# A change to a kernel

A Trainium2 kernel in raw Bass. Each change is traced through the code before it is run; then its result is given, and at the end why.

## The inputs

From the reference program:

~~~python
kernel_name = 'mk_audio_tower_d1_tok_audfeat256_r4_e2b839'
~~~

The reference program's inputs, by name, type and shape:

~~~text
x: float32 [64, 1, 10240]
L0_tok_conv0_w: float32 [128, 1, 10]
L0_tok_conv0_b: float32 [128]
L0_tok_conv1_w: float32 [128, 128, 8]
L0_tok_conv1_b: float32 [128]
L0_tok_conv2_w: float32 [128, 128, 4]
L0_tok_conv2_b: float32 [128]
L0_tok_conv3_w: float32 [128, 128, 4]
L0_tok_conv3_b: float32 [128]
L0_tok_n0_w: float32 [128]
L0_tok_n0_b: float32 [128]
L0_tok_n1_w: float32 [128]
L0_tok_n1_b: float32 [128]
L0_tok_n2_w: float32 [128]
L0_tok_n2_b: float32 [128]
L0_tok_n3_w: float32 [128]
L0_tok_n3_b: float32 [128]
L0_tok_n4_w: float32 [128]
L0_tok_n4_b: float32 [128]
L0_tok_mlp_w1: float32 [128, 512]
L0_tok_mlp_b1: float32 [512]
L0_tok_mlp_w2: float32 [512, 512]
L0_tok_mlp_b2: float32 [512]
L0_tok_mlp_w3: float32 [512, 1]
L0_tok_mlp_b3: float32 [1]
L0_attn_Wq: float32 [64, 64]
L0_attn_bq: float32 [64]
L0_attn_Wk: float32 [64, 64]
L0_attn_bk: float32 [64]
L0_attn_Wv: float32 [64, 64]
L0_attn_bv: float32 [64]
L0_ffn_route_id: int32 [64]
L0_ffn_Wi: float32 [128, 64]
L0_ffn_bi: float32 [128]
L0_ffn_Wr: float32 [2, 16, 128, 128]
L0_ffn_br: float32 [2, 16, 128]
L0_ffn_Ws: float32 [2, 1, 128, 128]
L0_ffn_bs: float32 [2, 1, 128]
L0_ffn_Wo: float32 [64, 128]
L0_ffn_bo: float32 [64]
~~~

## The kernel

This version passes the check below. Parts that the changes do not touch are left out, as marked.

~~~python
import math
from contextlib import ExitStack
import concourse.bass as bass
from concourse import mybir
F32 = mybir.dt.float32
F32R = mybir.dt.float32r
BF16 = mybir.dt.bfloat16
I32 = mybir.dt.int32
ALU = mybir.AluOpType
ACT = mybir.ActivationFunctionType
AX = mybir.AxisListType
P = 128
B = 64
# ... lines 14 to 19 left out
GS = 4
NG = B // GS
# ... lines 22 to 24 left out
NSETS = B // SET
# ... lines 26 to 38 left out
DM = 512
KC = DM // P
LSTEP = 32
LROWS = LSTEP * (KC - 1) + 1
# ... lines 43 to 53 left out
def conv_tiles(g):
    return ([(1, s) for s in range(4)] if g < NG else []) + ([(3, 0)] if 0 <= g - 2 < NG else []) + \
        ([(2, 0), (2, 1)] if 0 <= g - 1 < NG else [])
def norm_tiles(g):
    return ([(2, 0), (2, 1)] if 0 <= g - 2 < NG else []) + \
        ([(1, s) for s in range(4)] if 0 <= g - 1 < NG else []) + ([(3, 0)] if 0 <= g - 3 < NG else [])
# ... lines 60 to 63 left out
LAST = NG + 2
# ... lines 65 to 70 left out
def convs_before(g):
    return before(g, conv_tiles, 2)
# ... lines 73 to 83 left out
def each_iteration(eng, step, before_last=None):
    for g in range(LAST + 1):
        if g == LAST and before_last:
# ... lines 87 to 90 left out
def has(g, what):
    if not isinstance(g, int):
        return True
    return {"conv1": g < NG, "conv2": 0 <= g - 1 < NG, "conv3": 0 <= g - 2 < NG, "next": g + 1 < NG,
            "batch": 0 <= g - 1 and g <= LAST}[what]
def tiles_of(g, tiles, full):
    return tiles(g) if isinstance(g, int) else full
BASE = (("F", [P, B * T3], F32), ("cols", [P, NCOLS], F32), ("ident", [P, P], F32),
        ("bc", [P, 3], F32))
BOTH_FIRST = (("W1", [P, 2, DM], F32R), ("raw", [P, (KC + 1) * DM], F32), ("wc1", [P, 2, 8, P], F32R),
# ... lines 101 to 120 left out
TAIL_EARLY_SECOND = (("wx", [P, 2, NE, EW], F32), ("wsh", [P, 2, EW], F32), ("wattn", [P, 3, P], F32),
                     ("bv", [P, 2, P], F32), ("bo", [P, D], F32), ("wi", [P, P], F32), ("wo", [P, D], F32),
                     ("LG", [B, KC, T3], F32), ("csT", [P, B, 2], F32), ("WM", [P, SLOTS, GS, D], F32),
                     ("FT", [P, W, GS, P], F32), ("st", [P, SLOTS, 3, GS, 6], F32), ("mv", [P, SLOTS, 3, GS, 2], F32),
                     ("sd", [P, SLOTS, 3, 2, GS], F32), ("Xn", [P, SLOTS, 2, P], F32), ("H0", [P, SLOTS, GS, D], F32),
                     ("Xa", [P, SLOTS, 2, GS, D], F32), ("imp", [B, T3], F32), ("impn", [B, T3], F32),
                     ("ones", [B, T3], F32), ("steps_between", [P, GS, 2, D], F32), ("cs_less_n", [P, 2 * GS, D + 1], F32),
                     ("cs", [B, T3 + 1], F32), ("isum", [B, 2], F32), ("iota", [P, D + 1], F32), ("route", [1, B], I32),
                     ("b3", [B, 1], F32), ("power", [P, GS], F32))
def row_bytes(table):
    return sum(math.prod(shape[1:]) * (2 if dt == BF16 else 4) for _, shape, dt in table)
def buffers(nc, base):
    sb = {}
    def lay(at, table):
        for name, shape, dt in table:
            sb[name] = at.enter_context(nc.sbuf_tensor(name, shape, dt))
# ... lines 137 to 163 left out
def pull(steps, n):
    for _ in range(n):
        next(steps, None)
# ... lines 167 to 217 left out
class Signals:
    def __init__(self, nc, ctx):
# ... lines 220 to 228 left out
        self.w2_high = sem("w2_high")
# ... lines 230 to 254 left out
        self.mlp_in = sem("mlp_in")
        self.psetup = sem("psetup")
        self.r_in = [sem(f"r_in{i}") for i in range(RSLOTS)]
        self.conv0_done = sem("conv0_done")
# ... lines 259 to 264 left out
        self.y_done = sem("y_done")
# ... lines 266 to 322 left out
def convolutions(nc, a, sb, s, bank):
# ... lines 324 to 333 left out
    ones_out, wsetup, mlp_in, psetup, r_in, conv0_done = s.ones_out, s.wsetup, s.mlp_in, s.psetup, s.r_in, s.conv0_done
    h0_high, h0_low, h0_pads, conv1_done, conv2_done = s.h0_high, s.h0_low, s.h0_pads, s.conv1_done, s.conv2_done
    conv3_done, y_done, var_done, vs_done, iv_done = s.conv3_done, s.y_done, s.var_done, s.vs_done, s.iv_done
    rs_done, roots_out, wide_in, n_done, relu_done = s.rs_done, s.roots_out, s.wide_in, s.n_done, s.relu_done
    ah_done, al_done, a_pads = s.ah_done, s.al_done, s.a_pads
    raw1, raw2 = raw_weights(sb["raw"])
    W2, z_gelu = second_weights(R), s.z_gelu
    scratch = nc.dram_tensor("scratch", (2 * NTAP, B * T0), F32, kind="Internal").ap()
# ... lines 342 to 346 left out
        at = square_of(tile, par)
# ... lines 348 to 364 left out
    def sync(sp):
# ... lines 366 to 400 left out
        def step(g, par):
# ... lines 402 to 408 left out
            if g == NSETS * SET_GROUPS - SET_GROUPS:
                rows_stored(sp, NSETS - 1)
                for dst, name in ((raw1, "mlp1"), (raw2, "mlp2")):
                    sp.dma_start(dst, a[name]).then_inc(mlp_in, 16)
            rows(0)
            if has(g, "batch"):
# ... lines 415 to 425 left out
    def gpsimd(pool):
        nc.gpsimd.memset(R[:, :, :].bitcast(F32), 1.0).then_inc(ones_out, 1)
        pool.wait_ge(ones_out, 1)
        def low(m):
            pool.wait_ge(high_ready, m + 1)
            at = row_slot(m)
            nc.gpsimd.tensor_tensor(at[:, 1, :], ps[:, m % 3, :], at[:, 0, :].bitcast(F32), ALU.subtract).then_inc(low_ready, 1)
        for m in range(NTAP):
            low(m)
        def load(clip):
            slot = clip % RSLOTS
            if clip % SET == 0:
                rows_stored(pool, clip // SET)
            if clip >= RSLOTS:
                pool.wait_ge(conv0_done, 4 * (clip - RSLOTS) + 4)
            src = scratch[:, clip * T0:(clip + 1) * T0]
            pool.dma_start(R[0:2 * NTAP, slot, :], src).then_inc(r_in[slot], 16)
            pool.dma_start(R[2 * NTAP:TAPROWS, slot, :], src[0:NTAP, :]).then_inc(r_in[slot], 16)
        for clip in range(RSLOTS):
            load(clip)
        def borders0(clip, slot):
            first = (clip + RSLOTS) % SET == 0
            if clip + RSLOTS < B and not first:
                load(clip + RSLOTS)
            waits_behind(pool, x_in, 16, (h0_low, clip * 4 + 4), (conv1_done, clip - 1))
            t = A0[:, slot]
            for (r, c), (r1, c1) in (((2, 0), (2, 1)), ((3, 0), (1, 1)), ((0, T1 + 1), (2, T1)), ((1, T1 + 1), (1, T1))):
                nc.gpsimd.tensor_copy(t[:, :, r, c:c + 1], t[:, :, r1, c1:c1 + 1].bitcast(F32))\
                    .then_inc(h0_pads, 1)
            if clip + RSLOTS < B and first:
                load(clip + RSLOTS)
        def borders(g, n, tile):
            level, s = tile
            if level == 3:
                return
            waits_behind(pool, x_in, 16, (al_done, splits_before(g) + n + 1))
            buf, w, c = (A1, T2, slice(s, s + 1)) if level == 1 else (A2, T3, slice(2 * s, 2 * s + 2))
            nc.gpsimd.tensor_copy(buf[:, :, 1, c, 0:1], buf[:, :, 1, c, 1:2].bitcast(F32)).then_inc(a_pads, 1)
            nc.gpsimd.tensor_copy(buf[:, :, 0, c, w + 1:w + 2], buf[:, :, 0, c, w:w + 1].bitcast(F32))\
                .then_inc(a_pads, 1)
        borders0(0, 0)
        def step(g, par):
            norms = tiles_of(g, norm_tiles, FULLN)
            for m in rows_at(g, 0):
                low(m)
            if has(g, "conv1"):
                for t in range(3):
# ... lines 473 to 478 stand in the diff
                low(m)
            if has(g, "next"):
                borders0(g * 4 + 4, 0)
        each_iteration(pool, step)
    def scalar(act, ahead_steps):
        last = TAPROWS
        for dst, src in ((cols[:, :], a["cols"]), (ident[:, :], a["ident"]),
                         (w0[0:last + 1], a["w0"][0:last + 1]), (w0[last + 1:RROWS], a["w0"][last:last + 1]),
                         (w0k[0:last + 1], a["w0k"][0:last + 1]), (w0k[last + 1:RROWS], a["w0k"][last:last + 1])):
            act.dma_start(dst, src).then_inc(const_in, 16)
        act.wait_ge(gram_steps, 3)
        nc.scalar.activation(Gs[:, :], bank[5][0:NTAP, 0:NTAP], ACT.Copy).then_inc(gram_act, 1)
        act.wait_ge(tg_clear, 1)
        act.wait_ge(gram_act, 1)
        for t in range(1, BLK, 2):
            act.dma_start(TG[STR0 * t:STR0 * t + K0, t, :], Gs[0:K0, :]).then_inc(tg_in, 16)
        def turned_out(j):
            act.wait_ge(turned, j + 1)
            until(act, quad_done, j - 1)
            src = bank[j % 2] if j < NSTEP else bank[7]
            nc.scalar.activation(XT0[0:BW, j % 2, :], src[0:BW, 0:SBLK * P], ACT.Copy).then_inc(xt0_ready, 1)
        def high(m):
            act.wait_ge(scaled, m + 1)
            if row_times(m):
                act.wait_ge(row_out(m), 16 * row_times(m))
            nc.scalar.activation(row_slot(m)[:, 0, :], ps[:, m % 3, :], ACT.Copy).then_inc(high_ready, 1)
        def roots(group):
            act.wait_ge(inv_ready, group + 1)
            nc.scalar.activation(rstd0[:, :], var0[:, :], ACT.Sqrt).then_inc(rstd_ready, 1)
        for j in range(NSTEP):
            turned_out(j)
        roots(0)
        for m in range(NTAP):
            high(m)
        def relu0(clip, slot, r):
            act.wait_ge(conv0_done, clip * 4 + (r + 1))
            until(act, conv1_done, clip - 1)
            nc.scalar.activation(A0[:, slot, 0, r, 1:T1 + 1], P0[r][:, :], ACT.Relu).then_inc(h0_high, 1)
        def centre(g, par, n, tile):
            level, s = tile
            src = conv_bank(g, n)
            done, count = {1: (conv1_done, g * 4 + (s + 1)), 2: (conv2_done, (g - 1) * 2 + (s + 1)),
                           3: (conv3_done, g - 1)}[level]
            act.wait_ge(done, count)
            until(act, n_done, norms_before(g))
            bias = bc[:, level - 1:level]
            nc.scalar.activation(sums_of(par, tile), src[:, :], ACT.Identity, bias=bias)
            until(act, var_done, g - 1 if tile == (1, 0) else g)
            nc.scalar.activation(squares_of(par, tile), src[:, :], ACT.Square, bias=bias).then_inc(y_done, 1)
        def relu(g, par, n, tile):
            level, s = tile
            at = norms_before(g) + n
            slot = n % NRING
            act.wait_ge(n_done, at + 1)
            src = N[:, slot, :]
            if level == 3:
                dst = F[:, bass.ds((g - 3) * (GS * T3), GS * T3)]
            elif level == 1:
                src = src.rearrange("p (q r) -> p r q", r=2)
                dst = AF[:, slot, :].rearrange("p (r q) -> p r q", r=2)
            else:
                src = src.rearrange("p (s q r) -> p r s q", r=2, s=2)
                dst = AF[:, slot, :].rearrange("p (r s q) -> p r s q", r=2, s=2)
            if level != 3:
# ... lines 543 to 553 stand in the diff
            act.wait_ge(iv_done, g * 4)
            until(act, n_done, norms_before(g))
            nc.scalar.activation(rs[:, :], iv[:, :], ACT.Sqrt).then_inc(rs_done, 1)
        act.wait_ge(psetup, 1)
        for r in range(4):
            relu0(0, 0, r)
        def step(g, par):
            tiles = tiles_of(g, conv_tiles, FULL)
            norms = tiles_of(g, norm_tiles, FULLN)
            conv1 = has(g, "conv1")
            for m in rows_at(g, 0):
                high(m)
            if conv1:
                for t in range(3):
                    for r in range(4):
                        relu0(g * 4 + (t + 1), (t + 1) % 2, r)
                        if r == 1 and t == 1 and has(g, "batch"):
                            batch_roots(g)
                        if (t, r) in ((1, 0), (2, 1)):
                            for m in rows_at(g, t):
                                high(m)
                        if r == 2 and step_at(g, t):
                            turned_out(step_at(g, t))
                    if t == 1 and root_at(g):
                        roots(root_at(g))
                    if t == 2:
                        for m in rows_at(g, 3):
                            high(m)
                    centre(g, par, t, tiles[t])
            else:
                pull(ahead_steps, 3)
                batch_roots(g)
            relus = [lambda n=n: relu(g, par, n, norms[n]) for n in range(len(norms))]
# ... lines 587 to 604 stand in the diff
                order.insert(min(2, len(relus)), lambda: turned_out(step_at(g, 3)))
            for work in order:
                work()
            for m in rows_at(g, 4):
                high(m)
        each_iteration(act, step)
    def vector(dve, ahead_steps):
        count = [0]
        def chain(ins):
            count[0] += 1
            ins.then_inc(wsetup, 1)
            dve.wait_ge(wsetup, count[0])
        nc.vector.memset(onesC[:, :], 1.0 / P).then_inc(ones_set, 1)
        nc.vector.memset(XT0[ONES:ONES + 32, :, :], 1.0)
        nc.vector.memset(TG[:, :, :], 0.0).then_inc(tg_clear, 1)
        dve.wait_ge(c0_in, 16)
        dve.wait_ge(gram_steps, 1)
        nc.vector.tensor_tensor(c0c[:, :], c0[:, :], bank[4][:, 0:NTAP], ALU.subtract).then_inc(gram_steps, 1)
        dve.wait_ge(const_in, 96)
        chain(nc.vector.tensor_reduce(w0m[:, 0:1], w0[:, 0, :], AX.X, ALU.add))
        chain(nc.vector.tensor_scalar(w0m[:, 1:2], w0m[:, 0:1], w0k[:, 0:1], 1.0 / P, ALU.mult, ALU.mult))
        chain(nc.vector.tensor_scalar(w0t[:, 0, :], w0[:, 0, :], w0m[:, 1:2], None, ALU.subtract))
        chain(nc.vector.tensor_tensor(w0t[:, 0, :], w0t[:, 0, :], w0[:, 1, :], ALU.mult))
        chain(nc.vector.tensor_copy(w0p[:, :], w0t[:, 0, :]))
        chain(nc.vector.tensor_tensor(w0t[:, 1, :], w0t[:, 0, :], w0p[:, :].bitcast(F32), ALU.subtract))
        chain(nc.vector.tensor_reduce(part0[:, 0:1], ident[0:RROWS, 2 * NTAP:TAPROWS], AX.X, ALU.add))
        chain(nc.vector.tensor_tensor(part0[:, 1:2], part0[:, 0:1], ident[0:RROWS, RROWS - 1:RROWS], ALU.add))
        chain(nc.vector.tensor_scalar(part0[:, 2:3], part0[:, 1:2], -1.0, 1.0, ALU.mult, ALU.add))
        chain(nc.vector.tensor_scalar(w0t[:, 0, :], w0p[:, :].bitcast(F32), part0[:, 2:3], None, ALU.mult))
        chain(nc.vector.memset(W0[:, :].bitcast(F32), 0.0))
        chain(nc.vector.scalar_tensor_tensor(W0[0:RROWS, :], w0t[:, 1, :], part0[:, 1:2], w0t[:, 0, :], ALU.mult, ALU.add))
        def quadratic(j):
            i, d = j % NSTEP, j % 2
            dve.wait_ge(quad_done, j + 1)
            z = quad_bank(j)[:, 0:STEP_T * NTAP].rearrange("p (t k) -> p t k", k=NTAP)
            nc.vector.tensor_tensor(prod[:, d, :].rearrange("p (t k) -> p t k", k=K0), z[:, :, 0:K0],
                                    patches(xs, i), ALU.mult).then_inc(prod_done, 1)
            dve.wait_ge(prod_done, j + 1)
            nc.vector.tensor_reduce(red[:, d, :], prod[:, d, :].rearrange("p (t k) -> p t k", k=K0), AX.X,
                                    ALU.add).then_inc(red_done, 1)
            dve.wait_ge(red_done, j + 1)
            nc.vector.tensor_tensor(var0[:, i * STEP_T:(i + 1) * STEP_T], red[:, d, :], z[:, :, K0], ALU.add)\
                .then_inc(var_ready, 1)
        def scale(m):
# ... lines 649 to 669 left out
        pull(inverse(0), 2)
# ... lines 671 to 690 left out
        pull(split_taps(wc1, 0), 5)
# ... lines 692 to 709 left out
            dve.wait_ge(relu_done, at + 1)
            if level == 1:
                src = AF[:, slot, :].rearrange("p (r q) -> p r q", r=2)
                hi, lo = (A1[:, part, :, s, 1:T2 + 1] for part in range(2))
                until(dve, conv2_done, (g - 1) * 2)
            else:
                src = AF[:, slot, :].rearrange("p (r s q) -> p r s q", r=2, s=2)
                hi, lo = (A2[:, part, :, 2 * s:2 * s + 2, 1:T3 + 1] for part in range(2))
                until(dve, conv3_done, g - 2)
            nc.vector.tensor_copy(hi, src).then_inc(ah_done, 1)
            dve.wait_ge(ah_done, splits_before(g) + n + 1)
            nc.vector.tensor_tensor(lo, src, hi.bitcast(F32), ALU.subtract).then_inc(al_done, 1)
        for r in range(4):
            low0(0, 0, r)
        def step(g, par):
            norms = tiles_of(g, norm_tiles, FULLN)
            conv1 = has(g, "conv1")
            batch = has(g, "batch")
            between = iter(())
            if g == 0:
                between = split_taps(wc23, 8)
            elif batch:
                between = inverse_variances(g)
            for m in rows_at(g, 0):
                scale(m)
            if conv1:
                for r in range(4):
                    low0(g * 4 + 1, 1, r)
                    if not has(g, "next"):
                        if r < 2:
                            w1_part(r)
                        else:
                            pull(ahead_steps, 1)
                    if r >= 1:
                        pull(between, 1)
            pull(between, 5)
            for m in rows_at(g, 1):
                scale(m)
            inverses = inverse(root_at(g), (slice(0, CH // 2), slice(CH // 2, CH))) if root_at(g) else iter(())
            if conv1:
                for r in range(4):
                    low0(g * 4 + 2, 0, r)
                    if r == 0 and step_at(g, 0):
                        quadratic(step_at(g, 0))
# ... lines 754 to 760 stand in the diff
                    quadratic(step_at(g, 1))
                low0(g * 4 + 3, 1, 1)
                for m in rows_at(g, 2):
                    scale(m)
                low0(g * 4 + 3, 1, 2)
                low0(g * 4 + 3, 1, 3)
            for m in rows_at(g, 3):
                scale(m)
            for n in range(8):
                for part in NORM_ORDER[n]:
                    if part < len(norms):
                        normalise(g, par, part, norms[part])
                for part in SPLIT_ORDER[n]:
                    if part < len(norms):
                        split(g, par, part, norms[part])
                if n in (1, 4) and step_at(g, 2 + n // 4):
                    quadratic(step_at(g, 2 + n // 4))
                if n >= 4 and conv1:
                    if has(g, "next"):
                        low0(g * 4 + 4, 0, n - 4)
                    else:
                        w2_low_part(n - 4)
# ... lines 783 to 789 stand in the diff
            dve.wait_ge(vs_done, g)
            for part in range(4):
                c = slice(part * P, (part + 1) * P)
                nc.vector.reciprocal(iv[:, c], vs[:, c]).then_inc(iv_done, 1)
                yield
        def w1_part(part):
            dve.wait_ge(mlp_in, 32)
            if part == 0:
                nc.vector.tensor_copy(sb["W1"][:, 0], raw1).then_inc(s.w1_split, 1)
            else:
                dve.wait_ge(s.w1_split, 1)
                nc.vector.tensor_tensor(sb["W1"][:, 1], raw1, sb["W1"][:, 0].bitcast(F32), ALU.subtract).then_inc(s.w1_split, 1)
        def w2_low_part(k):
            dve.wait_ge(conv0_done, B * 4)
            dve.wait_ge(s.w2_high, k + 1)
            nc.vector.tensor_tensor(W2[:, 1, k, :], raw2[:, k, :], W2[:, 0, k, :].bitcast(F32), ALU.subtract)\
                .then_inc(s.w2_low, 1)
        each_iteration(dve, step)
    def tensor(pe, ahead_steps):
        pe.wait_ge(c0_in, 16)
        pe.wait_ge(ones_set, 1)
        nc.tensor.matmul(bank[4][:, 0:NTAP], onesC[:, :], c0[:, :], start=True, stop=True).then_inc(gram_steps, 1)
        pe.wait_ge(gram_steps, 2)
        nc.tensor.matmul(bank[5][0:NTAP, 0:NTAP], c0c[:, :], c0c[:, :], start=True, stop=True).then_inc(gram_steps, 1)
        pe.wait_ge(const_in, 96)
        nc.tensor.matmul(bank[4][:, 16:19], onesC[:, :], cols[:, CB:CB + 3], start=True, stop=True)\
            .then_inc(gram_steps, 1)
        pe.wait_ge(tg_in, 16 * (BLK + 1))
        def turn(j):
            i, d = j % NSTEP, j % 2
            pe.wait_ge(x_in, 16 * (j // NSTEP + 1))
            until(pe, *((xt0_ready, j - 1) if j < NSTEP else (var_ready, j)))
            dst = bank[d] if j < NSTEP else bank[7]
            o = i * STEP_T * STR0
            for t in range(SBLK):
                mm = nc.tensor.transpose(dst[0:BW, t * P:(t + 1) * P],
                                         xs[:, o + t * BLK * STR0:o + t * BLK * STR0 + BW], ident[:, :])
            mm.then_inc(turned, 1)
        def quad(j):
            pe.wait_ge(xt0_ready, j + 1)
            if j < NSTEP:
                until(pe, var_ready, j - 1)
            for t in range(SBLK):
                c = slice(t * BLK * NTAP, (t + 1) * BLK * NTAP)
                mm = nc.tensor.matmul(quad_bank(j)[:, c], XT0[0:BW + 1, j % 2, t * P:(t + 1) * P],
# ... lines 835 to 841 left out
        def conv0(clip, r, slot):
# ... lines 843 to 846 left out
            nc.tensor.matmul(P0[r][:, :], W0[:, :], R[:, slot, :].rearrange("p (e r q) -> p r e q", e=CHUNKS, r=4)[:, r], start=True, stop=True)\
                .then_inc(conv0_done, 1)
        def conv1(g, s, fill):
            clip = g * 4 + s
            until(pe, y_done, left_before(g, s))
# ... lines 852 to 869 left out
        def conv_small(g, level, s, fill, done):
# ... lines 871 to 875 left out
            until(pe, y_done, left_before(g, at))
# ... lines 877 to 894 left out
            conv_small(g, 2, s, fill, splits_before(g) + norms.index((1, 2 * s + 1)) + 1)
        def conv3(g, fill):
            norms = tiles_of(g, norm_tiles, FULLN)
            conv_small(g, 3, 0, fill, splits_before(g) + norms.index((2, 1)) + 1)
        def variances(g, par):
            tiles = tiles_of(g, conv_tiles, FULL)
            pe.wait_ge(y_done, convs_before(g + 1))
            until(pe, vs_done, g)
            begun = set()
            for tile in sorted(tiles, key=lambda t: lane_of(t)[1]):
                group, turn = lane_of(tile)
                last = tile == max((t for t in tiles if lane_of(t)[0] == group), key=lambda t: lane_of(t)[1])
                mm = nc.tensor.matmul(V[group * VROWS:(group + 1) * VROWS, :], selV[:, turn, :],
                                      squares_of(par, tile), start=group not in begun, stop=last)
                begun.add(group)
            mm.then_inc(var_done, 1)
        pe.wait_ge(psetup, 1)
        for r in range(4):
            conv0(0, r, 0)
        def step(g, par):
            tiles = tiles_of(g, conv_tiles, FULL)
            conv1_on = has(g, "conv1")
            def patch(r):
                if conv1_on and has(g, "next"):
                    conv0(g * 4 + 4, r, 0)
            def fills(s):
                f = {}
                if s == 0 and has(g, "batch"):
                    f[8] = lambda: variances(g - 1, 1 - par)
                if step_at(g, s):
                    f[14 if s < 3 else 22] = lambda: turn(step_at(g, s))
                if s and step_at(g, s - 1):
                    f[4] = lambda: quad(step_at(g, s - 1))
                if s == 3:
                    return f
                f = {**f, **{1 + 5 * r: lambda r=r: conv0(g * 4 + (s + 1), r, (s + 1) % RSLOTS) for r in range(4)}}
                return f
            in_conv3 = {4: lambda: patch(0), 9: lambda: patch(1)}
            if step_at(g, 3):
                in_conv3[6] = lambda: quad(step_at(g, 3))
            in_conv2 = {3: lambda: patch(2), 8: lambda: patch(3)}
            if conv1_on:
                conv1(g, 0, fills(0))
            if g >= NG:
# ... lines 939 to 945 stand in the diff
                conv1(g, 3, fills(3))
            if conv1_on and has(g, "next"):
                conv3(g, in_conv3) if has(g, "conv3") else [work() for work in in_conv3.values()]
                if has(g, "conv2"):
                    conv2(g, 0, in_conv2)
                    conv2(g, 1, {})
                else:
# ... lines 953 to 968 stand in the diff
                pull(ahead_steps, 4)
                conv3(g, {})
        each_iteration(pe, step)
    return Engines(sync, gpsimd, scalar, vector, tensor)
MLP_ORDER = ((2, 0), (1, 0), (1, 1), (2, 1), (1, 2), (1, 3), (2, 2), (2, 3))
PASSES = ((0, 0), (0, 1), (1, 0))
def mlp_order(i):
    return [t for t in MLP_ORDER if t[0] == 2 or i + 1 < NG]
def mlp_before(i):
    return i * 8 + KC
LOGIT_BANK = 2
def z_bank(n):
    return (0, 1, 7)[n % 3]
def bank_free(n):
    return max(n - 2, 0)
MLP_CHUNKS = mlp_before(NG - 1) + KC
class Half:
    def __init__(self, nc, ctx, i):
        self.rows = slice(i * B // 2, (i + 1) * B // 2)
        self.groups = (i + 1) * NG // 2
        self.steps, self.turned, self.ready = (
            ctx.enter_context(nc.semaphore(f"{name}{i}")) for name in ("imp_steps", "cs_turned", "csT_ready"))
def importance_add(nc, dve, half, sb, s):
    r = half.rows
    nc.vector.memset(sb["ones"][r, :], 1.0).then_inc(half.steps, 1)
    nc.vector.memset(sb["cs"][r, 0:1], 0.0).then_inc(half.steps, 1)
    for par in range(2):
        dve.wait_ge(s.logits_in[par], 16 * KC * half.groups // 2)
    nc.vector.tensor_reduce(sb["impn"][r, :], sb["LG"][r, :, :].rearrange("b k t -> b t k"), AX.X, ALU.add).then_inc(half.steps, 1)
def importance_sigmoid(nc, act, half, sb):
    act.wait_ge(half.steps, 3)
    nc.scalar.activation(sb["imp"][half.rows, :], sb["impn"][half.rows, :], ACT.Sigmoid, bias=sb["b3"][half.rows, :])\
        .then_inc(half.steps, 1)
def importance_cumulate(nc, dve, half, sb):
    imp, impn, isum, ones, cs = sb["imp"], sb["impn"], sb["isum"], sb["ones"], sb["cs"]
    r = half.rows
    dve.wait_ge(half.steps, 4)
    nc.vector.tensor_scalar(impn[r, :], imp[r, :], TEMP, None, ALU.add).then_inc(half.steps, 1)
    dve.wait_ge(half.steps, 5)
    nc.vector.tensor_reduce(isum[r, 0:1], impn[r, :], AX.X, ALU.add).then_inc(half.steps, 1)
    dve.wait_ge(half.steps, 6)
    nc.vector.reciprocal(isum[r, 1:2], isum[r, 0:1]).then_inc(half.steps, 1)
    dve.wait_ge(half.steps, 7)
    nc.vector.tensor_scalar(imp[r, :], impn[r, :], isum[r, 1:2], float(D), ALU.mult, ALU.mult).then_inc(half.steps, 1)
    dve.wait_ge(half.steps, 8)
    nc.vector.tensor_tensor_scan(cs[r, 1:T3 + 1], ones[r, :], imp[r, :], 0.0, ALU.mult, ALU.add).then_inc(half.steps, 1)
def importance_turn(nc, pe, half, sb, banks):
    r = half.rows
    pe.wait_ge(half.steps, 9)
    for k in range(2):
        nc.tensor.transpose(banks[k][:, 0:B // 2], sb["cs"][r, 1 - k:1 - k + T3], sb["ident"][r, r]).then_inc(half.turned, 1)
def importance_out(nc, act, half, sb, banks):
    act.wait_ge(half.turned, 2)
    for k in range(2):
        nc.scalar.activation(sb["csT"][:, half.rows, k], banks[k][:, 0:B // 2], ACT.Copy).then_inc(half.ready, 1)
# ... lines 1024 to 1040 left out
def importance_mlp(nc, a, sb, s, bank):
# ... lines 1042 to 1045 left out
    tail_loaded, tail_summed, conv0_done, conv1_done = s.tail_loaded, s.tail_summed, s.conv0_done, s.conv1_done
    var_done, n_done, relu_done, y_done = s.var_done, s.n_done, s.relu_done, s.y_done
    raw1, raw2 = raw_weights(raw)
    W2 = second_weights(R)
# ... lines 1050 to 1055 left out
    def first_parts(par, part, k):
        at = (part * KC + k) * DM
# ... lines 1058 to 1060 left out
    def sync(sp):
        def logit_rows_out(i):
            par, hf = i % 2, i * GS
            sp.wait_ge(logit_rows, i + 1)
            for r in range(KC):
                src = Lrow[LSTEP * r:LSTEP * r + 1, par, :].rearrange("p (b t) -> p b t", t=T3)
                sp.dma_start(LG[hf:hf + GS, r, :], src).then_inc(s.logits_in[par], 16)
        sp.wait_ge(relu_done, norms_before(LAST + 1))
# ... lines 1069 to 1076 left out
        for i in range(2, NG):
# ... lines 1078 to 1093 left out
    def scalar(act, tail_steps):
        def gelu(n, layer, k, i):
            act.wait_ge(z_sums, n + 1)
            if layer == 1:
                if i == 0:
                    act.wait_ge(var_done, NG - 1)
                    until(act, z_low, k)
                elif i == 1:
                    act.wait_ge(var_done, NG)
                    act.wait_ge(z_low, KC)
                else:
                    act.wait_ge(z_low, (i - 1) * KC + (k + 1))
                dst, b = first_layer(i, k), CM1 + k
            else:
                if i < 2:
                    act.wait_ge(n_done, norms_before(NG + i))
# ... lines 1110 to 1113 left out
        def logits(i):
            act.wait_ge(logit_sums, i + 1)
            if i < 2:
                act.wait_ge(s.w1_split, 2)
                act.wait_ge(s.w2_low, KC)
            else:
                act.wait_ge(s.logits_in[i % 2], 16 * KC * (i // 2))
            nc.scalar.activation(Lrow[:, i % 2, :], bank[LOGIT_BANK][0:LROWS, :], ACT.Copy).then_inc(logit_rows, 1)
        for k in range(KC):
            gelu(k, 1, k, 0)
            yield
        for i in range(NG):
            for j, (layer, k) in enumerate(mlp_order(i)):
# ... lines 1127 to 1134 left out
                pull(tail_steps, PRIMED["scalar"].get((i, j), 0))
                yield
        logits(NG - 1)
    def vector(dve, tail_steps):
        def split_f(i):
            if i == 1:
                dve.wait_ge(conv1_done, B)
# ... lines 1142 to 1147 left out
        def split_z(n, i, k):
            dve.wait_ge(z_gelu, n + 1)
            if i < 2:
                dve.wait_ge(conv1_done, B - 1 + i)
            hi, lo = (first_parts(i % 2, part, k) for part in range(2))
            nc.vector.tensor_copy(hi, first_layer(i, k)).then_inc(z_high, 1)
            dve.wait_ge(z_high, i * KC + (k + 1))
            nc.vector.tensor_tensor(lo, first_layer(i, k), hi.bitcast(F32), ALU.subtract).then_inc(z_low, 1)
        dve.wait_ge(relu_done, norms_before(LOOP_FROM + 1))
        part = features(0)
        nc.vector.tensor_copy(part[:, 0, :], F[:, 0:DM]).then_inc(f_high, 1)
        yield
        dve.wait_ge(f_high, 1)
        nc.vector.tensor_tensor(part[:, 1, :], F[:, 0:DM], part[:, 0, :].bitcast(F32), ALU.subtract).then_inc(f_low, 1)
        yield
        split_f(1)
        yield
        for k in range(KC):
            split_z(k, 0, k)
            yield
        for i in range(NG):
            for j, (layer, k) in enumerate(mlp_order(i)):
                if layer == 1:
                    split_z(mlp_before(i) + j, i + 1, k)
                if (i, j) == (9, 1):
                    importance_add(nc, dve, half, sb, s)
                if (i, j) == (9, 6):
                    importance_cumulate(nc, dve, half, sb)
                if j + 1 == len(mlp_order(i)) and i + 2 < NG:
                    split_f(i + 2)
                pull(tail_steps, PRIMED["vector"].get((i, j), 0))
                yield
    def tensor(pe, tail_steps):
        def piece(n, layer, k, i, kc):
            if kc == 0:
                until(pe, z_gelu, bank_free(n))
                if n == 2:
                    pe.wait_ge(s.var_ready, NSETS * NSTEP)
            depth = 1 if layer == 1 else KC
            for at, (w, x) in enumerate(PASSES):
                if layer == 1:
                    lhs, rhs = W1[:, w, k * P:(k + 1) * P], features(i % 2)[:, x, :]
                else:
                    lhs, rhs = W2[:, w, kc, k * P:(k + 1) * P], first_parts(i % 2, x, kc)
                mm = nc.tensor.matmul(bank[z_bank(n)][:, :], lhs, rhs, start=(kc == 0 and at == 0),
                                      stop=(kc == depth - 1 and at == 2))
            if kc == depth - 1:
                mm.then_inc(z_sums, 1)
# ... lines 1196 to 1202 stand in the diff
                mm = nc.tensor.matmul(bank[LOGIT_BANK][row, :], cols[:, CW3 + k:CW3 + k + 1], second_layer(i % 2, k),
                                      start=True, stop=True)
            mm.then_inc(logit_sums, 1)
        pe.wait_ge(s.w1_split, 2)
        pe.wait_ge(f_low, 1)
        for k in range(KC):
            piece(k, 1, k, 0, 0)
            yield
        pe.wait_ge(s.w2_low, KC)
        for i in range(NG):
            for j, (layer, k) in enumerate(mlp_order(i)):
                n = mlp_before(i) + j
                if j == 0:
                    pe.wait_ge(z_low, i * KC + KC)
                if (layer, k) == (1, 0):
                    pe.wait_ge(f_low, i + 2)
                depth = 1 if layer == 1 else KC
                for kc in range(depth):
                    piece(n, layer, k, i + 1 if layer == 1 else i, kc)
                    if kc + 1 == depth:
                        if j == 0 and i > 0:
                            logits(i - 1)
                        if (i, j) == (10, 0):
                            importance_turn(nc, pe, half, sb, first_banks(bank))
                        pull(tail_steps, PRIMED["tensor"].get((i, j), 0))
                    yield
        logits(NG - 1)
    return Engines(sync, gpsimd, scalar, vector, tensor)
def first_banks(bank):
    return bank[6], bank[3]
def expert_banks(bank):
    return bank[2], bank[7]
ROUNDS = NG // W
LAG = {"front": 2, "first": 1, "second": 0, "experts": -1}
def groups(k, part):
    first = (k + LAG[part]) * W
    return [q for q in range(first, first + W) if 0 <= q < NG]
def pool_attend_experts(nc, a, sb, s, bank, out):
    F, cols, ident, HF, PR, H1, mx, prob_sums = sb["F"], sb["cols"], sb["ident"], sb["HF"], sb["PR"], sb["H1"], sb["mx"], sb["prob_sums"]
    XT, QK, Vt, PT, H1b, GW, O, wx, wattn, bv = sb["XT"], sb["QK"], sb["Vt"], sb["PT"], sb["H1b"], sb["GW"], sb["O"], sb["wx"], sb["wattn"], sb["bv"]
    bo, wi, wo, WM, FT, st, mv, sd, Xn, H0 = sb["bo"], sb["wi"], sb["wo"], sb["WM"], sb["FT"], sb["st"], sb["mv"], sb["sd"], sb["Xn"], sb["H0"]
    Xa, route, power = sb["Xa"], sb["route"], sb["power"]
    constants, wm_steps, f_turned, ft_ready, pooled = s.constants, s.wm_steps, s.f_turned, s.ft_ready, s.pooled
    stats, moments, var_eps, invroot, normed, norm_turned = s.stats, s.moments, s.var_eps, s.invroot, s.normed, s.norm_turned
# ... lines 1247 to 1263 left out
    def sync(sp):
        sp.wait_ge(tail_summed, 1 + 2 * NE // SUMMED)
        sp.wait_ge(s.logit_sums, NG)
# ... lines 1267 to 1274 left out
        for q in range(NG):
            sp.wait_ge(o_ready, q + 1)
            sp.dma_start(out[q * GS:(q + 1) * GS].rearrange("b c d -> c b d"), O[:, q % S]).then_inc(stored[q % S], 16)
            if q + S < NG:
                fetch(q + S)
        for h in range(S):
            sp.wait_ge(stored[h], 16 * (NG // S))
    def gpsimd(pool):
        nc.gpsimd.memset(power[:, :], -0.5).then_inc(constants, 1)
        nc.gpsimd.memset(Vt[:, :, :, D:D + 1], 1.0).then_inc(constants, 1)
        def weights(q):
            pool.wait_ge(halves[q * GS // (B // 2)].ready, 2)
# ... lines 1287 to 1310 left out
    def scalar(act):
# ... lines 1312 to 1316 left out
        def turned(i, src, q):
            act.wait_ge(norm_turned[1 + i], q + 1)
            until(act, (qkv_done, hidden_done[0])[i], q - S + 1)
            nc.scalar.activation(XT[:, q % S, i].rearrange("p a c -> p (a c)"), src(q)[:, 0:2 * P], ACT.Copy)\
# ... lines 1321 to 1335 left out
        def probs_t(q):
            act.wait_ge(probs_turned, q + 1)
            until(act, attended, q - S + 1)
            nc.scalar.activation(PT[:, q % S], second_bank(q)[:, :].rearrange("p (b c) -> p b c", b=GS), ACT.Copy)\
# ... lines 1340 to 1604 left out
            for q in groups(k, "first"):
                turn_pooled(q)
                yield
            for q in groups(k, "experts"):
                hidden0(0, q)
                yield
            for q in groups(k, "experts"):
                hidden0(1, q)
                yield
            for q in groups(k, "second"):
                turn_probs(q)
                yield
            for q in groups(k, "front"):
                pool_time(q)
                yield
            for q in groups(k, "experts"):
                hidden(0, q)
                yield
            for q in groups(k, "second"):
                attend(q)
                yield
            for q in groups(k, "first"):
                turn_normed(0, first_bank, q)
                yield
            for q in groups(k, "experts"):
                hidden(1, q)
                yield
            for q in groups(k, "first"):
                queries_keys(q)
                yield
            for q in groups(k, "experts"):
                outputs(q)
                yield
            for q in groups(k, "first"):
                values(q)
                yield
            if k == 0:
                importance_turn(nc, pe, half, sb, expert_banks(bank))
    return Engines(sync, gpsimd, scalar, vector, tensor)
def second_weights(R):
    return R[:, :, :].rearrange("p w (k n) -> p w k n", k=KC)
def raw_weights(raw):
    return raw[:, 0:DM], raw[:, DM:DM + KC * DM].rearrange("p (k n) -> p k n", k=KC)
NORM_ORDER = ((0, 1), (), (2, 3), (4,), (5,), (6,), (), ())
# ... lines 1649 to 1658 stand in the diff
    return g // SET_GROUPS + 1
def step_at(g, place):
    if set_at(g) < NSETS and g % SET_GROUPS < 2:
        return set_at(g) * NSTEP + (g % SET_GROUPS) * 4 + place
    return 0
def root_at(g):
    return set_at(g) if set_at(g) < NSETS and g % SET_GROUPS == 2 else 0
def rows_at(g, place):
    if set_at(g) >= NSETS:
        return []
    return [set_at(g) * NTAP + k for k in ROWS_AT.get((g % SET_GROUPS, place), ())]
def row_of(tile):
    return {1: ROW1, 2: ROW2, 3: ROW3}[tile[0]] + tile[1]
def lane_of(tile):
    return (tile[1], 0) if tile[0] == 1 else ({(3, 0): 0, (2, 0): 1, (2, 1): 2}[tile], 1)
def square_of(tile, par):
    return NTILE * par if tile == (1, 0) else row_of(tile)
def splits_before(g):
    if isinstance(g, int):
        return sum(len([t for t in norm_tiles(i) if t[0] != 3]) for i in range(g))
    return g * 6 + (10 - 18)
def patches(xs, i):
    w = STEP_T * STR0
    first = xs[:, i * w:(i + 1) * w + STR0]
    return bass.AP(first.tensor, first.offset, [(XW, P), (STR0, STEP_T), (1, K0)])
def kernel(**x):
    import numpy as np
    import concourse.bacc as bacc
    from concourse.bass_utils import run_bass_kernel_spmd
    x = {k.replace("L0_", ""): np.asarray(v) for k, v in x.items()}
    f = np.float32
    def tap_major(w):
        return w.transpose(1, 2, 0)
    rows = np.zeros((K0ROWS, 2, P), f)
    kind = np.zeros((K0ROWS, 4), f)
    for q in range(3):
        for part in range(3):
            r = ROWS * q + NTAP * part
            rows[r:r + K0, 0] = x["tok_conv0_w"][:, 0, :].T
            rows[r + K0, 0] = x["tok_conv0_b"]
            rows[r:r + NTAP, 1] = x["tok_n0_w"]
            kind[r:r + NTAP, 0] = 1
        rows[ROWS * q + 3 * NTAP, 0] = x["tok_n0_b"]
        rows[ROWS * q + 3 * NTAP, 1] = 1
# ... lines 1703 to 1707 left out
    arrays = {
# ... lines 1709 to 1712 left out
        "cols": np.stack([x[f"tok_conv{i}_b"] for i in (1, 2, 3)] + [x[f"tok_n{i}_w"] for i in (1, 2, 3)]
                         + [x[f"tok_n{i}_b"] for i in (1, 2, 3)] + [x["tok_n4_w"], x["tok_n4_b"]]
                         + list(x["tok_mlp_b1"].reshape(KC, P)) + list(x["tok_mlp_b2"].reshape(KC, P))
                         + list(x["tok_mlp_w3"].reshape(KC, P)) + [two(x["attn_bq"]), two(x["attn_bk"]), x["ffn_bi"]], 1),
# ... lines 1717 to 1721 left out
    arrays.update({
        "mlp1": x["tok_mlp_w1"], "mlp2": x["tok_mlp_w2"].reshape(KC, P, DM).transpose(1, 0, 2),
        "b3": np.repeat(x["tok_mlp_b3"][:, None], B, 0),
# ... lines 1725 to 1735 left out
    out = nc.dram_tensor("out", (B, P, D), F32, kind="ExternalOutput").ap()
# ... lines 1737 to 1739 left out
~~~

## The check

Each version is built for the chip and then run in the instruction-level simulator with its race detector on. The run must end, and the outputs must be finite and agree with the reference within bounds. A version can fail by a data race, a semaphore race, a deadlock, NaN or inf, wrong values, a read of memory that it has not written, or a refusal by the build. The simulator fills memory that was never written with NaN and refuses most reads of bytes that still belong to an earlier tile.

## Change 1, to the kernel above

~~~diff
--- before.py
+++ after.py
@@ -473,6 +473,11 @@
                     borders0(g * 4 + (t + 1), (t + 1) % 2)
                     for m in rows_at(g, t + 1):
                         low(m)
+            if has(g, "conv1") and not has(g, "next"):
+                pool.wait_ge(mlp_in, 32)
+                pool.wait_ge(conv0_done, B * 4)
+                for k in range(KC):
+                    nc.gpsimd.tensor_copy(W2[:, 0, k, :], raw2[:, k, :]).then_inc(s.w2_high, 1)
             for n in range(len(norms)):
                 borders(g, n, norms[n])
             for m in rows_at(g, 4):
@@ -543,11 +548,6 @@
                 until(act, al_done, splits_before(g) + max(n - NRING + 1, 0))
             nc.scalar.activation(dst, src, ACT.Relu, scale=cols[:, CG + level - 1:CG + level],
                                  bias=cols[:, CN + level - 1:CN + level]).then_inc(relu_done, 1)
-        def w2_high_part(k):
-            if k == 0:
-                act.wait_ge(mlp_in, 32)
-                act.wait_ge(conv0_done, (B - 1) * 4)
-            nc.scalar.activation(W2[:, 0, k, :], raw2[:, k, :], ACT.Copy).then_inc(s.w2_high, 1)
         def gelu_ahead():
             pull(ahead_steps, 1)
         def batch_roots(g):
@@ -587,18 +587,17 @@
             centres = [lambda n=n: centre(g, par, n, tiles[n]) for n in range(3 if conv1 else 0, len(tiles))]
             ahead = []
             if conv1:
-                ahead = [lambda r=r: relu0(g * 4 + 4, 0, r) for r in range(4)] if has(g, "next") else \
-                    [lambda k=k: w2_high_part(k) for k in range(KC)]
+                ahead = [lambda r=r: relu0(g * 4 + 4, 0, r) for r in range(4)] if has(g, "next") else []
             if conv1:
                 order = relus[:4] + centres[:1] + ahead[:1] + relus[4:5] + ahead[1:2] + relus[5:6] + centres[1:2] \
                     + relus[6:] + ahead[2:] + centres[2:]
                 if not has(g, "next"):
-                    order = relus[:4] + centres[:1] + ahead[:2] + relus[4:5] + ahead[2:3] + relus[5:6] + ahead[3:] + relus[6:] \
-                        + [gelu_ahead] + centres[1:2] + [gelu_ahead] + centres[2:3] + [gelu_ahead] + centres[3:] + [gelu_ahead]
+                    order = relus[:4] + centres[:1] + relus[4:6] + [gelu_ahead] * 2 + centres[1:2] + relus[6:] + [gelu_ahead] \
+                        + centres[2:3] + [gelu_ahead] + centres[3:]
             elif g == NG:
-                order = [gelu_ahead] * 3 + relus[:5] + [gelu_ahead] + relus[5:] + centres + [gelu_ahead]
+                order = [gelu_ahead] * 4 + relus[:2] + [gelu_ahead] + relus[2:] + [gelu_ahead] + centres
             elif g == NG + 1:
-                order = [gelu_ahead] * 3 + relus[:2] + [gelu_ahead] + relus[2:] + centres + [gelu_ahead]
+                order = [gelu_ahead] * 4 + relus[:2] + [gelu_ahead] + relus[2:] + centres
             else:
                 order = [gelu_ahead] * 3 + relus
             if step_at(g, 3):
@@ -754,7 +753,7 @@
                     if r in (1, 2):
                         pull(inverses, 1)
             else:
-                pull(ahead_steps, 3)
+                pull(ahead_steps, 6 if g < LAST else 3)
             if conv1:
                 low0(g * 4 + 3, 1, 0)
                 if step_at(g, 1):
@@ -783,7 +782,7 @@
             for m in rows_at(g, 4):
                 scale(m)
             if NG - 1 <= g < LAST:
-                pull(ahead_steps, 5)
+                pull(ahead_steps, 5 if conv1 else 2)
         def inverse_variances(g):
             dve.wait_ge(var_done, g)
             nc.vector.tensor_scalar(vs[:, :], V[:, :], 1.0 / (P - 1), EPS, ALU.mult, ALU.add).then_inc(vs_done, 1)
@@ -939,7 +938,7 @@
                 pull(ahead_steps, 0 if g == NG else 2)
             if g >= NG:
                 variances(g - 1, 1 - par)
-                pull(ahead_steps, 15 if g == NG else 14)
+                pull(ahead_steps, 20 if g == NG else 18)
             if conv1_on:
                 conv1(g, 1, fills(1))
                 conv1(g, 2, fills(2))
@@ -953,16 +952,14 @@
                     for work in in_conv2.values():
                         work()
             elif conv1_on:
-                pull(ahead_steps, 2)
+                pull(ahead_steps, 3)
                 conv3(g, {})
                 conv2(g, 0, {})
                 pull(ahead_steps, 1)
                 conv2(g, 1, {})
-                pull(ahead_steps, 1)
             elif g == NG:
                 pull(ahead_steps, 4)
                 conv3(g, {})
-                pull(ahead_steps, 1)
                 conv2(g, 0, {})
                 conv2(g, 1, {})
             elif g == NG + 1:
@@ -1196,7 +1193,7 @@
         def logits(i):
             pe.wait_ge(z_gelu, mlp_before(i) + mlp_order(i).index((2, KC - 1)) + 1)
             if i == 0:
-                pe.wait_ge(y_done, convs_before(NG + 1))
+                pe.wait_ge(y_done, FIRST_WIDE)
             until(pe, logit_rows, i)
             for k in range(KC):
                 row = slice(LSTEP * k, LSTEP * k + 1)
@@ -1649,10 +1646,15 @@
 SPLIT_ORDER = ((0,), (1,), (2,), (3,), (4,), (5,), (6,), ())
 INNER_TAPS = ((0, 0), (0, 1), (1, 2), (1, 3))
 BORDER_TAPS = ((1, 0), (1, 1), (0, 2), (0, 3))
+FIRST_WIDE = convs_before(NG - 1) + GS
 def conv_bank_of(g, n):
-    return 2 + (convs_before(g) + n) % 2
+    at = convs_before(g) + n
+    return 2 + at % 2 if at < FIRST_WIDE else (5, 6, 3)[(at - FIRST_WIDE) % 3]
 def left_before(g, n):
-    return max(convs_before(g) + n - 1, 0)
+    at = convs_before(g) + n
+    if at < FIRST_WIDE:
+        return max(at - 1, 0)
+    return (0, 0, at - 3)[at - FIRST_WIDE] if at < FIRST_WIDE + 3 else at - 2
 SET_GROUPS = SET // GS
 ROWS_AT = {(2, 2): (0, 1), (2, 3): (2, 3), (2, 4): (4, 5), (3, 0): (6, 7), (3, 1): (8, 9, 10)}
 def set_at(g):
~~~

### Trace

1. The hunks in order:
 - Pool, g = 15 only: waits on `mlp_in` 32 and `conv0_done` 256, then four copies `raw2` -> `W2[:, 0, k, :]`, each incrementing `w2_high`.
 - ACT: `w2_high_part` goes, with its waits on `mlp_in` and `conv0_done`.
 - ACT: the orders of relus, centres and gelus at g = 15, 16, 17.
 - DVE: six pulls before the norms at g = 16, 17 (was 3), two after (was 5).
 - PE: pulls of 20/18 after `variances`; 3, 1, 0 at g = 15; one pull dropped at g = 16.
 - `logits(0)` waits `y_done` at `FIRST_WIDE`.
 - `conv_bank_of` and `left_before`: banks 5, 6, 3 from `FIRST_WIDE` on.

2. Constants: B = 64, GS = 4, NG = 16, LAST = 18. `conv_tiles` gives 4, 6, then 7 tiles for g = 2..15, then 3, 1, 0. So `convs_before(15)` = 4+6+13*7 = 101 and `FIRST_WIDE` = 105. Indices: 101..104 are the conv1 tiles of g = 15; 105, 106, 107 are conv3, conv2, conv2; 108..110 belong to g = 16; 111 to g = 17. `each_iteration` runs `for g in range(LAST + 1)`, so the comparisons see integers.

3. Does each new bank wait for its last reader? Banks: 105->5, 106->6, 107->3, 108->5, 109->6, 110->3, 111->5. Index 107 waits `y_done` 104. Bank 3's last narrow tile is the odd 103, whose Square makes `y_done` 104, so that is exact. Indices 108, 109, 110, 111 wait 106, 107, 108, 109, which are the ends of 105, 106, 107, 108. ACT is strict FIFO, so the Identity read precedes the Square's increment. All closed by `at - 3` and `at - 2`.

4. Indices 105 and 106 wait for 0. What held banks 5 and 6? The banks of `P0` and `V` are set in lines left out. If they are `P0` rows, the last writer is `conv0` of clip 63 inside `conv1(15, 2)`, read by `relu0` and `low0`. PE issues `conv1(15, 3)` first, which consumes the A0 halves those reads produce; its wait lines are left out, but `conv3` follows that data on the same in-order queue. The first gram use of bank 5 is long over. `V` cannot be placed from the printed lines.

5. Bank 2 for logits: its last conv tile is 104, the even one, finished at `y_done` 105. `wait_ge(y_done, FIRST_WIDE)` is exactly that count, and no later conv uses bank 2. `importance_turn` at (10, 0) uses banks 6 and 3; PE has by then passed `variances(17)`, which waits `y_done` 112.

6. Pool copies: `W2` is a view of `R`, its first half being slot 0. Could `conv0` still read slot 0? The wait is 256, all 64 clips times four, and the DMAs into R precede those matmuls through `r_in`. SBUF to SBUF, fp32 in and the dtype of R out: Pool already writes that dtype in `low`. `raw2` is loaded under `mlp_in`, two DMAs of 16, the full 32. The reader is `w2_low_part`, which waits `w2_high` k+1; PE waits `w2_low`. `w2_high` has one incrementing engine. Consecutive copies touch separate k, so the Q7 caveat of the Trainium skill's GPSIMD page does not bite.

7. Does Pool at g = 15 stall something needed for 256? `conv0` of clip 63 needs a load issued in an earlier `borders0` and relu/low of clip 62, none behind this block. The borders after it wait on `al_done`; conv2 just starts later. No cycle.

8. ACT lost two waits. `gelu` waits `z_sums` 1; PE reaches that after all conv0 and after `w1_split` 2, which follows `mlp_in` 32. Ordering is inherited.

9. Deadlock at g = 15. PE pulls pieces 0, 1, 2 (`w1_split`, `f_low` come early in DVE's step), conv3, conv2(0), piece 3 (`z_gelu` 1), conv2(1). ACT: relus 0..3, centre 3, relus 4, 5, gelu 0, gelu 1. Gelu 1 waits `z_low` 1, which DVE gives only after its norm loop. Does that loop need anything behind gelu 1? Its splits are parts 0..5, whose relus are all issued; the `w2_low_part` calls need Pool only. So DVE reaches `split_f(1)` and `split_z(0)`. Then centre 4, relu 6, gelu 2, centre 5, gelu 3 (`z_sums` 4, piece 3). It closes.

10. g = 16. `variances(15)` waits `y_done` 108, already issued on ACT. Each i below 15 holds 20 PE yields, so 20 pulls finish i = 0 (n = 4..11) and 4 more do n = 12 plus `logits(0)`, needing `z_gelu` 12. ACT: gelus 4, 5, 6, `batch_roots`, 7..10, relus 0, 1, gelu 11, relus 2..6, gelu 12, centres. DVE does `inverse_variances` first, then six steps, the last `split_z` wanting `z_gelu` 10, supplied before any relu. That yields `z_low` 8 for n = 12. Gelu 12 waits `n_done` of `norms_before(17)`; every relu of the step is already issued, so DVE gets there. No wait points at conv3(16), which comes after. Closed.

11. g = 17. PE's two pulls are n = 13, 14; n = 13 needs `f_low` 3, from `split_f(2)` in DVE's trailing two pulls of g = 16. Then `variances(16)` (`y_done` 111), 18 pulls to n = 20 with `logits(1)` (`z_gelu` 20), and four pulls to the second part of n = 23 (`z_gelu` 21, `f_low` 4). ACT has 13 + 8 = 21 gelus, the last being n = 20 after relus 0, 1 and before the centre that needs conv3. `f_low` 4 comes after DVE's three norms, whose splits need from ACT only relus 0 and 1. Exactly enough.

12. g = 18. Two pulls end n = 23, so ACT's three gelus 21..23 precede `batch_roots` safely. `variances(17)` then precedes the 18 pulls; ACT and DVE leave the loop and continue their generators, and nothing they need waits behind PE's extra pulls. DVE's totals, 7 + 8 + 8, are unchanged.

13. Overwrites by earlier gelus: first layer i = 0 waits `var_done` 15, i = 1 waits 16, i = 2 waits `z_low`; these waits are not moved. `split_z` for i = 2 rewrites the parity-0 parts after `z_gelu` 14, hence after PE finished n = 13 and all of i = 0.

14. Forecast: no failing step is found. The riskiest access is conv3 of g = 15 into bank 5 with a wait of 0; it is closed by `conv1(15, 3)` consuming clip 63's activations before it on PE, provided bank 5 is a `P0` row, which is not printed. The tight counts (`z_gelu` 21, `y_done` 104 and 105) all hold.

Verdict before the run: it passes the check (chance of passing: 82 in 100).

### Result

The version passed the check. It also gave the right result on a Trainium2 chip.

## Why change 1 passed

A near version deadlocked:

~~~text
DeadlockException: Deadlock detected!
simulate(): machine quiescent with 24 timeline(s) still parked — deadlock:
  Core 0: DVE waits for ACT, ACT waits for DVE.
  Core 0: DVE is stuck at I-7813 (EventSemaphore, just before kernel.py:718): relu_done (Sem168) is 105 and must be >= 106. ACT I-5024 (Activation, kernel.py:549) would add 1, but comes 2 instructions after I-5021, where ACT is stuck; 6 more instructions would add to it.
  Core 0: ACT is stuck at I-5021 (Activation, kernel.py:1110): n_done (Sem167) is 107 and must be >= 108. DVE I-7819 (TensorTensor, kernel.py:701) would add 1, but comes 4 instructions after I-7813, where DVE is stuck; 4 more instructions would add to it.
[cut]
~~~

From that version to this one:

~~~diff
--- before.py
+++ after.py
@@ -596,5 +596,5 @@
                         + centres[2:3] + [gelu_ahead] + centres[3:]
             elif g == NG:
-                order = [gelu_ahead] * 4 + relus[:2] + [gelu_ahead] + relus[2:4] + [gelu_ahead] + relus[4:] + centres
+                order = [gelu_ahead] * 4 + relus[:2] + [gelu_ahead] + relus[2:] + [gelu_ahead] + centres
             elif g == NG + 1:
                 order = [gelu_ahead] * 4 + relus[:2] + [gelu_ahead] + relus[2:] + centres
@@ -1194,5 +1194,5 @@
             pe.wait_ge(z_gelu, mlp_before(i) + mlp_order(i).index((2, KC - 1)) + 1)
             if i == 0:
-                pe.wait_ge(y_done, convs_before(NG + 1))
+                pe.wait_ge(y_done, FIRST_WIDE)
             until(pe, logit_rows, i)
             for k in range(KC):
@@ -1650,10 +1650,10 @@
 def conv_bank_of(g, n):
     at = convs_before(g) + n
-    return 2 + at % 2 if at < FIRST_WIDE else (5, 6, 3, 2)[(at - FIRST_WIDE) % 4]
+    return 2 + at % 2 if at < FIRST_WIDE else (5, 6, 3)[(at - FIRST_WIDE) % 3]
 def left_before(g, n):
     at = convs_before(g) + n
     if at < FIRST_WIDE:
         return max(at - 1, 0)
-    return at - 3 if at >= FIRST_WIDE + 2 else 0
+    return (0, 0, at - 3)[at - FIRST_WIDE] if at < FIRST_WIDE + 3 else at - 2
 SET_GROUPS = SET // GS
 ROWS_AT = {(2, 2): (0, 1), (2, 3): (2, 3), (2, 4): (4, 5), (3, 0): (6, 7), (3, 1): (8, 9, 10)}
~~~

The tightest place is ACT's order at `g == NG`, where the change adds gelu 12. Numbered from `mlp_before(1)` = 12, it is the first layer-2 gelu of i = 1, so it waits `n_done` for `norms_before(17)` = 4 + 6 + 14*7 = 108, all seven norms of the step.

DVE interleaves norms with splits. With `NORM_ORDER` and `SPLIT_ORDER`, its sixth norm is followed by split 4, which waits `relu_done` 106, and only then comes norm 6, the one that makes 108. Relu 4 must therefore stand ahead of gelu 12 on ACT's queue. The line `relus[2:] + [gelu_ahead] + centres` does that.

The near version had `relus[2:4] + [gelu_ahead] + relus[4:]`. Its message shows exactly that cycle: `relu_done` 105 = 101 + 4, with 106 wanted by DVE; `n_done` 107 = 101 + 6, with 108 wanted by ACT. The relu that DVE needs comes two instructions after ACT's stuck wait. The rule comes from the code and the message: an in-order queue must not wait on a result that depends on its own later instruction.

The other differences between the two versions concern banks and `y_done`; the printed part of the message names neither.

The trace in hindsight. Step 10 decided it: gelu 12 waits `norms_before(17)` with every relu of the step already issued, which is the exact point where the near version locked.

Step 9 is false in one clause, "the `w2_low_part` calls need Pool only": the function also has `dve.wait_ge(conv0_done, B * 4)`, 256 increments from PE. The last of those matmuls, clip 63's, are issued as fills of `conv1(15, 2)`, ahead of the pulls and `conv3` in PE's step, so its conclusion stands.

Steps 4 and 14 rested on a guess that bank 5 holds `P0` rows, and step 4 could not place `V`; those lines are left out. The pass shows no bank conflict in the simulated run but does not show the layout. It does settle the pull counts of steps 9 to 12 for that run.

To carry over. When a work item is moved within an in-order engine's list, compute the count it waits for and check that everything the producer needs from this same engine to reach that count stands earlier in the list; here all relus that feed the splits interleaved with the norms.
